# A change to a kernel

A Trainium2 kernel in raw Bass. Each change is traced through the code before it is run; then its result is given, and at the end why.

## The inputs

From the reference program:

~~~python
kernel_name = 'mk_early_fusion_d2_tok_img1024_r4_232fd7'
~~~

The reference program's inputs, by name, type and shape:

~~~text
x: float32 [16, 3, 96, 96]
txt: float32 [16, 128, 256]
L0_tok_cls_token: float32 [1, 1, 256]
L0_tok_cls_pos_embedding: float32 [1, 1, 256]
L0_tok_ln1_g: float32 [768]
L0_tok_ln1_b: float32 [768]
L0_tok_W: float32 [768, 256]
L0_tok_bias: float32 [256]
L0_tok_ln2_g: float32 [256]
L0_tok_ln2_b: float32 [256]
L0_attn_wq: float32 [256, 256]
L0_attn_wk_a: float32 [64, 256]
L0_attn_wk_b: float32 [256, 64]
L0_attn_wv_a: float32 [64, 256]
L0_attn_wv_b: float32 [256, 64]
L0_attn_wo: float32 [256, 256]
L0_ffn_w_red: float32 [256, 16]
L0_ffn_wg: float32 [8, 16]
L0_ffn_w1: float32 [8, 256, 1024]
L0_ffn_b1: float32 [8, 1024]
L0_ffn_w2: float32 [8, 1024, 256]
L0_ffn_b2: float32 [8, 256]
L1_attn_Wqk: float32 [256, 128]
L1_attn_bqk: float32 [128]
L1_attn_gamma: float32 [2, 128]
L1_attn_beta: float32 [2, 128]
L1_attn_Wv: float32 [256, 256]
L1_attn_bv: float32 [256]
L1_attn_rel_emb: float32 [32, 1]
L1_ffn_router_w: float32 [256, 8]
L1_ffn_router_b: float32 [8]
L1_ffn_w1: float32 [8, 256, 1024]
L1_ffn_b1: float32 [8, 1024]
L1_ffn_w2: float32 [8, 1024, 256]
L1_ffn_b2: float32 [8, 256]
~~~

## The kernel

This version passes the check below. Parts that the changes do not touch are left out, as marked.

~~~python
import math
from contextlib import ExitStack
import numpy as np
import concourse.bass as bass
from concourse import mybir
ALU = mybir.AluOpType
ACT = mybir.ActivationFunctionType
AX = mybir.AxisListType
F32 = mybir.dt.float32
F16 = mybir.dt.float16
F32R = mybir.dt.float32r
BF16 = mybir.dt.bfloat16
I32 = mybir.dt.int32
EPS = 1e-5
B, D = 16, 256
# ... lines 16 to 18 left out
TOK = B * SEQ
TP, NT = 120, 22
PT, NPT = 2 * NPATCH, B // 2
KP = PATCH // 128
GROUPS = (range(0, 5), range(5, 11), range(11, 16), range(16, 22))
DK = D // 128
NH, HD = 16, 16
# ... lines 26 to 29 left out
NU = NH // 2
OW = HD + 1
E, F, GD = 8, 1024, 16
FK = F // 128
# ... lines 34 to 37 left out
TOPK = 512
class Mem:
    pass
def tokenise(nc, sem, m, d):
    with ExitStack() as ctx:
# ... lines 43 to 53 left out
        cls = sb("cls_rows", [B, 2, D])
# ... lines 55 to 65 left out
        small_in, w_in = sem("tok_small_in"), sem("tok_w_in")
        eps_set, zero_set = sem("tok_eps_set"), sem("zero_set")
        st1_done, mv1_done, std1_done, rstd1_done = (sem(n) for n in ("st1", "mv1", "std1", "rstd1"))
        xn_ready, xp_ready, xg_ready, xT_ready, y_ready, tok_ready = (
            sem(n) for n in ("xn_ready", "xp_ready", "xg_ready", "xT_ready", "y_ready", "tok_ready"))
# ... lines 71 to 80 left out
        in_first = [g for g, ts in enumerate(GROUPS) if ts.stop * TP <= B // 2 * SEQ]
        in_second = [g for g in range(len(GROUPS)) if g not in in_first]
        with nc.Block() as block:
            @block.sync
            def _(sp):
# ... lines 86 to 93 left out
                for n, name in enumerate(("cls", "cls_pos")):
                    sp.dma_start(cls[:, n, :], d[name].to_broadcast([B, D])).then_inc(small_in, 16)
                sp.dma_start(w[:], d["tok_w"].rearrange("(c p) n -> p c n", p=128)).then_inc(w_in, 16)
# ... lines 97 to 118 left out
            def _(pe):
                def turn(j):
# ... lines 121 to 128 left out
                turn(0)
                turn(1)
                pe.wait_ge(w_in, 16)
                for j in range(NPT):
                    if j + 2 < NPT:
                        turn(j + 2)
# ... lines 135 to 140 left out
                    last.then_inc(y_ready, 1)
            @block.gpsimd
            def _(pool):
# ... lines 144 to 147 left out
                for j in range(NPT):
                    pool.wait_ge(xg_ready, j + 1)
                    if j >= 2:
                        pool.wait_ge(y_ready, j - 1)
# ... lines 152 to 171 left out
            def _(dve):
# ... lines 173 to 192 left out
                def project(j):
                    dve.wait_ge(y_ready, j + 1)
# ... lines 195 to 238 left out
def normalise(nc, sem, m, tag, source=None, source_pe=None, use_pe=None, on_sync=None, on_pool=None):
    with ExitStack() as ctx:
# ... lines 241 to 252 left out
        with nc.Block() as block:
# ... lines 254 to 291 left out
            def _(pe):
# ... lines 293 to 295 left out
                def turn(t):
# ... lines 297 to 309 left out
                for g in range(last_group + 1):
                    ahead = list(GROUPS[g + 2]) if g + 2 <= last_group else []
                    for n, t in enumerate(GROUPS[g]):
                        turn(t)
# ... lines 314 to 321 left out
            def _(act):
# ... lines 323 to 326 left out
                def keep(g):
                    for t in GROUPS[g]:
                        act.wait_ge(xp_ready, t + 1)
                        act.copy(m.xT[:, :, t * TP:(t + 1) * TP],
# ... lines 331 to 337 left out
def attend0(nc, sem, m):
    with ExitStack() as ctx:
# ... lines 340 to 345 left out
        v = sb("v", [128, 2, NU, 3, 4 * OW])
        vr = sb("v_rem", [3 * REM, 2, NU, 4, OW])
# ... lines 348 to 353 left out
        o = sb("o", [128, 2, 2, NU, HD])
        names = ("v_blank qd_blank ones lat_ps lat_sb q_ps q_sb k_ps k_sb kd_ready qd_ready v_ps v_sb s_ready max_ready "
                 "exps_done pT_ready pT_sb o_ready recip_ready o_norm oT_ready oT_done").split()
        (v_blank, qd_blank, ones, lat_ps, lat_sb, q_ps, q_sb, k_ps, k_sb, kd_ready, qd_ready, v_ps, v_sb, s_ready, max_ready,
         exps_done, pT_ready, pT_sb, o_ready, recip_ready, o_norm, oT_ready, oT_done) = (sem("a0_" + n) for n in names)
        ps = m.ps
        S, T, O, QB, KB = 0, 2, 4, 6, 7
        LOOPS = (B - 2) // 2
        def turns(eng, step):
            step(0, 0, True, False)
            with eng.Fori(0, LOOPS) as i:
                step(i * 2 + 1, 1, False, False)
                step(i * 2 + 2, 0, False, False)
            step(B - 1, 1, False, True)
        with nc.Block() as block:
            @block.tensor
            def _(pe):
# ... lines 371 to 373 left out
                        last = pe.matmul(ps[:, KB, 0:SEQ], m.wlat[:, c, :], m.xT[:, c, bass.ds(t * SEQ, SEQ)],
                                         start=(c == 0), stop=(c == DK - 1))
                    last.then_inc(lat_ps, 1)
                def project_q(t):
                    for n in range(DK):
                        for c in range(DK):
                            last = pe.matmul(ps[:, QB, n * SEQ:(n + 1) * SEQ], m.wq[:, c, n * 128:(n + 1) * 128],
                                             m.xT[:, c, bass.ds(t * SEQ, SEQ)], start=(c == 0), stop=(c == DK - 1))
                    last.then_inc(q_ps, 1)
                def project_k(t):
                    pe.wait_ge(lat_sb, t + 1)
                    for n in range(DK):
                        last = pe.matmul(ps[:, KB, n * SEQ:(n + 1) * SEQ], m.wkb[0:LAT, n * 128:(n + 1) * 128],
                                         lat[0:LAT, :], start=True, stop=True)
                    last.then_inc(k_ps, 1)
                def project_v(t):
                    pe.wait_ge(q_sb, t + 1)
                    pe.wait_ge(lat_sb, t + 1)
                    pe.matmul(ps[:, QB, 0:D], lat[LAT:128, 0:MAIN], m.wvb[LAT:128, :], start=True, stop=True)
                    pe.matmul(ps[0:3 * REM, QB, D:2 * D], lat3[LAT:128].rearrange("p t r -> p (t r)"),
                              m.wvb[LAT:128, :], start=True, stop=True).then_inc(v_ps, 1)
                def scores(t, n, u):
                    if u == 0:
                        pe.wait_ge(kd_ready, t + 1)
                        pe.wait_ge(qd_ready, t + 1)
                    pe.wait_ge(exps_done, t * NU + u + 1)
                    c, pr = u // 4, u % 4
                    pe.matmul(ps[:, S + u % 2, 0:2 * SEQ], q[:, n, c, 0:MAIN],
                              kd[:, n, c, 2 * pr:2 * pr + 2].rearrange("p h t -> p (h t)"), start=True, stop=True)
                    pe.matmul(ps[:, S + u % 2, 2 * SEQ:3 * SEQ], qd[:, n, c, pr].rearrange("p a t -> p (a t)"),
                              k[:, n, c, :], start=True, stop=True).then_inc(s_ready, 1)
                def turn_probs(g, n):
                    pe.wait_ge(exps_done, g + 3)
                    for s in range(3):
                        pe.transpose(ps[:, T + n, s * 128:(s + 1) * 128], p[:, n, 0:MAIN, s], m.ident[:])
                    pe.transpose(ps[0:3 * REM, T + n, 384:512], p[:, n, MAIN:SEQ, :].rearrange("p t s -> p (t s)"),
                                 m.ident[:]).then_inc(pT_ready, 1)
                def weigh_values(t, n, u):
                    bank, at = O + u // 4, (u % 4) * 4 * OW
                    if u == 0:
                        pe.wait_ge(v_sb, t + 1)
                    if u % 4 == 0:
                        pe.wait_ge(o_norm, t * 2 + u // 4 + 1)
                    pe.wait_ge(pT_sb, t * NU + u + 1)
                    out = ps[:, bank, at:at + 4 * OW]
                    for s in range(3):
                        pe.matmul(out, pT[:, u % 2, s * 128:(s + 1) * 128], v[:, n, u, s, :],
                                  start=(u % 4 == 0 and s == 0), stop=False, skip_group_check=True)
                    last = pe.matmul(out, pT[0:3 * REM, u % 2, 384:512], vr[:, n, u].rearrange("p a w -> p (a w)"),
                                     start=False, stop=True, skip_group_check=True)
                    if u % 4 == 3:
                        last.then_inc(o_ready, 1)
                def turn_out(t):
                    pe.wait_ge(o_norm, t * 2 + 4)
                    for s in range(2):
                        for ab in range(2):
                            last = pe.transpose(ps[:, KB, (2 * s + ab) * 128:(2 * s + ab + 1) * 128],
                                                o[:, s, ab].rearrange("p u w -> p (u w)"), m.ident[:])
                    last.then_inc(oT_ready, 1)
# ... lines 433 to 447 stand in the diff
                            if u == 1:
                                pe.wait_ge(v_sb, t + 1)
                                project_q(t + 1)
                            if u == 2:
                                project_k(t + 1)
                            if u == 3:
                                project_v(t + 1)
                project_latents(0)
                project_q(0)
# ... lines 457 to 464 stand in the diff
            def _(dve):
                dve.memset(v[:], 0.0).then_inc(v_blank, 1)
                dve.memset(ps[:, S:S + 4, :], 0.0)
                dve.wait_ge(v_blank, 1)
                for n in range(2):
                    for s, blk in ((0, 0), (1, 1), (2, 2), (2, 3)):
                        c = blk * OW + HD
                        dve.memset(v[:, n, :, s, c:c + 1], 1.0)
                    dve.tensor_copy(vr[:, n, :, :, HD], m.rem_mask[0:3 * REM, :].unsqueeze(1)
                                    .to_broadcast([3 * REM, NU, 4])).then_inc(ones, 1)
                def keep_k(t, n):
                    dve.wait_ge(k_ps, t + 1)
                    dve.tensor_copy(k[:, n], ps[:, KB, 0:DK * SEQ].rearrange("p (c t) -> p c t", c=DK)).then_inc(k_sb, 1)
                def keep_v(t, n):
                    dve.wait_ge(v_ps, t + 1)
                    vps = ps[:, QB, 0:D].rearrange("p (u a w) -> p u a w", u=NU, a=2)
                    rps = ps[0:3 * REM, QB, D:2 * D].rearrange("p (u a w) -> p u a w", u=NU, a=2)
                    vb = v[:, n].rearrange("p u s (a w) -> p u s a w", a=4)
                    for ab in range(2):
                        dve.tensor_copy(vb[:, :, ab, ab, 0:HD], vps[:, :, ab])
                    dve.tensor_copy(vb[:, :, 2, 2:4, 0:HD], vps)
                    for s in range(2):
                        last = dve.tensor_tensor(
                            vr[:, n, :, 2 * s:2 * s + 2, 0:HD], rps,
                            m.rem_mask[0:3 * REM, 2 * s:2 * s + 2].unsqueeze(1).unsqueeze(3)
                            .to_broadcast([3 * REM, NU, 2, HD]), ALU.mult)
                    last.then_inc(v_sb, 1)
                def normalise_out(t, half):
                    out = ps[:, O + half, 0:16 * OW].rearrange("p (u a w) -> p u a w", u=4, a=4)
                    dve.wait_ge(o_ready, t * 2 + half + 1)
                    dve.reciprocal(rs[:, half], out[:, :, :, HD]).then_inc(recip_ready, 1)
                    dve.wait_ge(recip_ready, t * 2 + half + 1)
                    dve.tensor_tensor(o[:].rearrange("p s a u w -> p u (s a) w")[:, 4 * half:4 * half + 4],
                                      out[:, :, :, 0:HD],
                                      rs[:, half].unsqueeze(3).to_broadcast([128, 4, 4, HD]), ALU.mult)\
                       .then_inc(o_norm, 1)
                def keep_probs(g, n):
                    dve.wait_ge(pT_ready, g + 1)
                    dve.tensor_copy(pT[:, n], ps[:, T + n, :]).then_inc(pT_sb, 1)
                def step(t, n, first, last):
                    for u in range(NU):
                        dve.wait_ge(s_ready, t * NU + u + 1)
                        dve.tensor_reduce(nmax[:, u % 2, :], ps[:, S + u % 2, 0:3 * SEQ]
                                          .rearrange("p (s t) -> p s t", s=3), AX.X, ALU.max, negate=True)\
                           .then_inc(max_ready, 1)
                        if not (first and u == 0):
                            keep_probs(t * NU + u - 1, (u - 1) % 2)
                        if u == 1 and not first:
                            normalise_out(t - 1, 1)
                        if u == 5:
                            normalise_out(t, 0)
                        if not last:
                            if u == 2:
                                keep_k(t + 1, 1 - n)
                            if u == 3:
                                keep_v(t + 1, 1 - n)
                dve.wait_ge(ones, 2)
                keep_k(0, 0)
                keep_v(0, 0)
                turns(dve, step)
                keep_probs(B * NU - 1, 1)
                normalise_out(B - 1, 1)
            @block.gpsimd
            def _(pool):
                pool.memset(qd[:], 0.0).then_inc(qd_blank, 1)
                pool.wait_ge(qd_blank, 1)
                def split_heads(t, n):
                    mask = m.head_mask[:]
                    pool.wait_ge(k_sb, t + 1)
                    for c in range(DK):
                        last = pool.tensor_tensor(kd[:, n, c], k[:, n, c].unsqueeze(1).to_broadcast([128, 8, SEQ]),
                                                  mask.unsqueeze(2).to_broadcast([128, 8, SEQ]), ALU.mult)
                    last.then_inc(kd_ready, 1)
                    pool.wait_ge(q_sb, t + 1)
                    for c in range(DK):
                        last = pool.tensor_tensor(
                            qd[:, n, c, :, :, 0:REM].rearrange("p u a t -> p (u a) t"),
                            q[:, n, c, MAIN:SEQ].unsqueeze(1).to_broadcast([128, 8, REM]),
                            mask.unsqueeze(2).to_broadcast([128, 8, REM]), ALU.mult)
                    last.then_inc(qd_ready, 1)
                with pool.Fori(0, B // 2) as i:
                    for n in range(2):
                        split_heads(i * 2 + n, n)
            @block.scalar
            def _(act):
                act.sem_inc(exps_done, 2)
                act.sem_inc(o_norm, 2)
                act.sem_inc(oT_done, 2)
                def keep_latents(t):
                    act.wait_ge(lat_ps, t + 1)
                    act.copy(lat[:], ps[:, KB, 0:SEQ])
                    act.copy(lat3[LAT:128], ps[LAT:128, KB, MAIN:SEQ].unsqueeze(2).to_broadcast([LAT, REM, 3]))\
                       .then_inc(lat_sb, 1)
                def keep_q(t, n):
                    act.wait_ge(q_ps, t + 1)
                    act.copy(q[:, n], ps[:, QB, 0:DK * SEQ].rearrange("p (c t) -> p c t", c=DK)).then_inc(q_sb, 1)
                def out_back(t):
                    act.wait_ge(oT_ready, t + 1)
                    act.copy(m.xT[:, :, bass.ds(t * SEQ, MAIN)],
                             ps[:, KB, 0:256].rearrange("p (a t) -> p a t", a=2))
                    for ab in range(2):
                        c0 = 256 + ab * (128 + REM_B)
                        last = act.copy(m.xT[:, ab, bass.ds(t * SEQ + MAIN, REM)], ps[:, KB, c0:c0 + REM])
                    last.then_inc(oT_done, 1)
                def step(t, n, first, last):
                    for u in range(NU):
                        act.wait_ge(max_ready, t * NU + u + 1)
                        for s in range(3):
                            x = act.activation(p[:, u % 2, :, s], ps[:, S + u % 2, s * SEQ:(s + 1) * SEQ], ACT.Exp,
                                               bias=nmax[:, u % 2, s:s + 1])
                        x.then_inc(exps_done, 1)
                        if u == 0 and not last:
                            keep_latents(t + 1)
                        if u == 1 and not last:
                            keep_q(t + 1, 1 - n)
                        if u == 6 and not first:
                            out_back(t - 1)
                keep_latents(0)
                keep_q(0, 0)
                turns(act, step)
                out_back(B - 1)
def project0_and_norm(nc, sem, m, d):
    y_ready = sem("wo_ready")
    ps = m.ps
    def on_sync(sp, h_ready, xn_ready):
        sp.dma_start(m.w_red[:], d["w_red"].rearrange("(c p) n -> p c n", p=128)).then_inc(m.w_red_in, 16)
        sp.wait_ge(m.zero_out, 16)
        for e in range(E):
            sp.dma_start(m.w2[:, e], d["w2"][e].rearrange("(c p) n -> p c n", p=128)).then_inc(m.expert_in, 16)
    def source_pe(pe, t, h_ready):
        if t >= 2:
            pe.wait_ge(h_ready, t - 1)
        for c in range(DK):
            last = pe.matmul(ps[0:TP, t % 2, 0:D], m.xT[:, c, t * TP:(t + 1) * TP], m.wo[:, c, :],
                             start=(c == 0), stop=(c == DK - 1))
        last.then_inc(y_ready, 1)
    def source(dve, t, h_ready):
        dve.wait_ge(y_ready, t + 1)
        dve.tensor_tensor(m.h[:, t, :], m.h[:, t, :], ps[0:TP, t % 2, 0:D], ALU.add).then_inc(h_ready, 1)
    def use_pe(pe, t):
        if t == 0:
            pe.wait_ge(m.w_red_in, 16)
        for c in range(DK):
            pe.matmul(ps[0:TP, RB, t * GD:(t + 1) * GD], m.xT[:, c, t * TP:(t + 1) * TP], m.w_red[:, c, :],
                      start=(c == 0), stop=(c == DK - 1))
    normalise(nc, sem, m, "_1", source, source_pe, use_pe, on_sync)
def combine0_and_norm(nc, sem, m):
    gathered = [sem(f"c0_gathered_{g}") for g in range(len(GROUPS))]
    def on_pool(pool):
        for g, tiles in enumerate(GROUPS):
            for t in tiles:
                pool.indirect_dma_start(m.back[:, t, :], None, m.ys,
                                        bass.IndirectOffsetOnAxis(m.slot[:, t:t + 1], 0)).then_inc(gathered[g], 16)
    def source(dve, t, h_ready):
        g = next(g for g, tiles in enumerate(GROUPS) if t in tiles)
        if t == GROUPS[g].start:
            dve.wait_ge(gathered[g], 16 * len(GROUPS[g]))
        dve.scalar_tensor_tensor(m.h[:, t, :], m.back[:, t, :], m.gate[:, t:t + 1], m.h[:, t, :],
                                 ALU.mult, ALU.add).then_inc(h_ready, 1)
    normalise(nc, sem, m, "_2", source=source, on_pool=on_pool)
def norm_and_router1(nc, sem, m, d, out):
    def on_sync(sp, h_ready, xn_ready):
        sp.dma_start(m.rw[:], d["router_w"].rearrange("(c p) n -> p c n", p=128)).then_inc(m.router_in, 16)
        sp.dma_start(m.rb[:], d["router_b"].to_broadcast([TP, E])).then_inc(m.router_in, 16)
        sp.dma_start(out.rearrange("(t p) d -> p t d", p=TP), m.h[:]).then_inc(m.rows_out, 16)
        for tiles in GROUPS:
            sp.wait_ge(xn_ready, tiles.stop)
            sp.dma_start(m.xrows.rearrange("(t p) d -> p t d", p=TP)[:, tiles.start:tiles.stop],
                         m.xn[:, tiles.start:tiles.stop]).then_inc(m.rows_out, 16)
    def use_pe(pe, t):
        if t == 0:
            pe.wait_ge(m.router_in, 32)
        for c in range(DK):
            pe.matmul(ps[0:TP, RB, t * E:(t + 1) * E], m.xT[:, c, t * TP:(t + 1) * TP], m.rw[:, c, :],
                      start=(c == 0), stop=(c == DK - 1))
    ps = m.ps
    normalise(nc, sem, m, "_3", use_pe=use_pe, on_sync=on_sync)
def build(nc, d, out):
    with ExitStack() as ctx:
# ... lines 644 to 671 left out
        with ExitStack() as layer0:
# ... lines 673 to 675 left out
            with ExitStack() as attn:
# ... lines 677 to 683 left out
                with ExitStack() as first:
                    m.wq_swap = sb("wq_swap", [128, DK, D], into=first)
                    m.wkb_swap = sb("wkb_swap", [128, D], into=first)
                    m.rot_cos = sb("rot_cos", [128, 2, D], into=first)
                    m.rot_sin = sb("rot_sin", [128, 2, D], into=first)
# ... lines 689 to 701 left out
            m.w2 = sb("w2", [128, E, FK, D], into=layer0)
# ... lines 703 to 714 left out
        m.ring2 = sb("expert_w2", [128, 2, FK, D])
# ... lines 716 to 727 left out
def route0(nc, sem, m, d):
    with ExitStack() as ctx:
# ... lines 730 to 744 left out
        before = tmp("before", [TP, TP])
# ... lines 746 to 750 left out
        first = tmp("first_max", [TP, NT])
# ... lines 752 to 767 left out
        step, exps, slots_ready, scattered = sem("r0_step"), sem("r0_exps"), sem("r0_slots"), sem("r0_scattered")
        ps = m.ps
        with nc.Block() as block:
            @block.sync
            def _(sp):
                loads = [(wg[:], d["wg"]),
# ... lines 774 to 777 left out
                for dst, src in loads:
# ... lines 779 to 803 left out
            def _(act):
                act.wait_ge(wgsum, 1)
                act.activation(wgs[:, 1:2], wgs[:, 0:1], ACT.Sqrt).then_inc(wgrt, 1)
                act.copy(red[:], ps[0:TP, RB, 0:NT * GD]).then_inc(red_sb, 1)
                act.wait_ge(red_ps, 1)
                act.copy(redT[:], ps[:, 1, 0:3 * TP].rearrange("p (g t) -> p g t", g=3)).then_inc(red_sb, 1)
# ... lines 810 to 812 left out
            def _(dve):
# ... lines 814 to 841 left out
                dve.tensor_reduce(first[:], eq[:], AX.X, ALU.min).then_inc(step, 1)
                dve.wait_ge(step, 5)
                dve.tensor_tensor(oh[:], over(first[:]), i8, ALU.is_equal).then_inc(step, 1)
# ... lines 845 to 891 left out
def experts0(nc, sem, m, d):
    with ExitStack() as ctx:
        def tmp(name, shape, dt=F32):
            return ctx.enter_context(nc.sbuf_tensor(name, shape, dt))
        b1T = tmp("b1T", [128, E * FK])
# ... lines 897 to 901 left out
        hT = tmp("e0_hT", [128, FK, SLOT])
        y = tmp("e0_y", [128, 2, D])
        x_in, y_out = [sem("e0_x_in_0"), sem("e0_x_in_1")], sem("e0_y_out")
        xp_ready, xT_ready, u_ready, u_sb, up_ready, hT_ready, y_ready, y_sb = (
# ... lines 906 to 914 left out
        with nc.Block() as block:
# ... lines 916 to 926 left out
            def _(pe):
                w1f = m.w1[:].rearrange("p e c f -> p (e c f)")
                w2f = m.w2[:].rearrange("p e c f -> p (e c f)")
                def turn_x(j, n, loads):
                    pe.wait_ge(x_in[n], loads * 16)
# ... lines 932 to 951 left out
                def down(j, n):
# ... lines 953 to 955 left out
                    for c in range(FK):
                        last = pe.matmul(ps[:, YB + n, 0:D], hT[:, c, :],
                                         w2f[:, bass.ds(e * (FK * D) + c * D, D)],
                                         start=(c == 0), stop=(c == FK - 1))
                    last.then_inc(y_ready, 1)
                def step(j, n, loads, more):
                    up(j, n)
                    down(j - 1, 1 - n)
                    if more:
                        turn_x(j + 1, 1 - n, loads)
# ... lines 966 to 977 left out
            def _(act):
                act.sem_inc(y_sb, 2)
                act.wait_ge(b_in, 32)
                def tile(j):
                    e = expert_of(act, j)
                    for f in range(2):
                        act.wait_ge(up_ready, j * 2 + f + 1)
                        for c in range(4):
                            last = act.activation(hT[:, f * 4 + c, :], ps[:, TB + f, c * 128:(c + 1) * 128],
                                                  ACT.Gelu, bias=b1T[:, bass.ds(e * FK + f * 4 + c, 1)])
# ... lines 988 to 992 left out
            def _(dve):
# ... lines 994 to 1001 left out
                def finish(j, n, stored):
                    e = expert_of(dve, j)
                    dve.wait_ge(y_ready, j + 1)
# ... lines 1005 to 1033 left out
def attend1(nc, sem, m, d):
    with ExitStack() as ctx:
        def sb(name, shape, dt=F32):
            return ctx.enter_context(nc.sbuf_tensor(name, shape, dt))
        PAIRS = B // 2
# ... lines 1039 to 1059 left out
        names = ("w_in zero rel_wide rel_ps rel_sb rel_out bias_in bias_sc x_rem qk_ps qk_sb q_sb k_sb v_ps v_sum v_sb "
                 "s_ps y_raw y_zero y_sb recip masked gelu attn o_ps o_sb turned added").split()
        (w_in, zero, rel_wide, rel_ps, rel_sb, rel_out, bias_in, bias_sc, x_rem, qk_ps, qk_sb, q_sb, k_sb, v_ps, v_sum,
# ... lines 1063 to 1072 left out
        with nc.Block() as block:
            @block.sync
            def _(sp):
                loads = [(wqk[:], d["wqk"].rearrange("(c p) n -> p c n", p=128)),
# ... lines 1077 to 1079 left out
                for dst, src in loads:
                    sp.dma_start(dst, src).then_inc(w_in, 16)
# ... lines 1082 to 1094 left out
            def _(pe):
                pe.wait_ge(w_in, 16 * 7)
# ... lines 1097 to 1130 left out
                def weigh_values(p):
                    pe.wait_ge(attn, p + 1)
                    if p >= 2:
                        pe.wait_ge(o_sb, p - 1)
                    for b in range(2):
                        bank = OB + 2 * (p % 2) + b
                        rows = slice(64 * b, 64 * b + REM)
                        for c in range(DK):
                            pe.matmul(ps[:, bank, c * SEQ:(c + 1) * SEQ], v[:, p, b, c * 128:(c + 1) * 128],
                                      at[:, p % 2, b * SEQ:(b + 1) * SEQ], start=True, stop=False, skip_group_check=True)
                            last = pe.matmul(ps[:, bank, c * SEQ + MAIN:(c + 1) * SEQ], v[rows, p, 2, c * 128:(c + 1) * 128],
                                             at[rows, p % 2, PAIR:W], start=False, stop=True, skip_group_check=True)
                    last.then_inc(o_ps, 1)
# ... lines 1144 to 1153 left out
                pe.wait_ge(k_sb, PAIRS)
# ... lines 1155 to 1157 left out
                for p in range(PAIRS):
# ... lines 1159 to 1162 left out
                    if p >= 1:
                        weigh_values(p - 1)
                turn_back(PAIRS - 2)
                weigh_values(PAIRS - 1)
                turn_back(PAIRS - 1)
            @block.gpsimd
            def _(pool):
                pool.memset(xr[:], 0.0).then_inc(zero, 1)
                pool.memset(bias[:], 0.0).then_inc(zero, 1)
                pool.wait_ge(w_in, 16 * 7)
# ... lines 1173 to 1193 left out
            def _(dve):
# ... lines 1195 to 1197 left out
                dve.wait_ge(w_in, 16 * 7)
                for p in range(PAIRS):
# ... lines 1200 to 1202 left out
                    dve.tensor_scalar(k[:, cols], qk[:, n], cst[:, 2:3], cst[:, 4:5], ALU.mult, ALU.add).then_inc(k_sb, 1)
# ... lines 1204 to 1245 left out
            def _(act):
                act.wait_ge(w_in, 16 * 7)
                for p in range(PAIRS):
                    act.wait_ge(qk_ps, p + 1)
                    if p >= 2:
                        act.wait_ge(q_sb, p - 1)
                        act.wait_ge(k_sb, p - 1)
# ... lines 1253 to 1260 left out
                def keep_out(p):
# ... lines 1262 to 1264 left out
                    act.copy(pair, ps[:, bank:bank + 2, 0:2 * SEQ].rearrange("p b (c t) -> p b c t", c=DK))\
# ... lines 1266 to 1279 left out
        step, exps = sem("s1_step"), sem("s1_exps")
# ... lines 1281 to 1315 left out
        before = tmp("before_c1", [TP, TP])
# ... lines 1317 to 1339 left out
        step, tie_ps, pos_ps, hot_ready, hot_used, found_ps = (
            sem("c1_" + n) for n in ("step", "tie_ps", "pos_ps", "hot", "hot_used", "found_ps"))
# ... lines 1342 to 1476 left out
                pe.sem_inc(hot_used, 2)
                with pe.Fori(0, NT // 2) as i:
                    for n in range(2):
                        pe.wait_ge(hot_ready, i * 2 + n + 1)
                        for e in range(E):
                            r = place[:, bass.ds(i * 2 + n, 1), e].rearrange("p a s r -> p (a s r)")
                            last = pe.matmul(ps[:, 6, e * 20:(e + 1) * 20], hot[:, n, e, :], r,
                                             start=False, stop=False, skip_group_check=True)
                        last.then_inc(hot_used, 1)
                pe.matmul(ps[:, 6, 0:E * 20], zeros[:, 0:128], zeros[:, 0:E * 20], start=False, stop=True,
                          skip_group_check=True).then_inc(found_ps, 1)
def experts1(nc, sem, m, d, out):
    with ExitStack() as ctx:
        def tmp(name, shape, dt=F32):
            return ctx.enter_context(nc.sbuf_tensor(name, shape, dt))
        NS = TOPK // 128
        PARTS = ((0, 0), (1, 0), (0, 1))
        WN = DK * F
        CH = WN // NS
        assert WN == FK * D
        b1T = tmp("e1_b1T", [128, E, FK])
        b2 = tmp("e1_b2", [128, E, D])
        xT = tmp("e1_xT", [128, 2, DK, TOPK], F32R)
        h = tmp("e1_h", [128, 2, TOPK])
        ysum = tmp("e1_ysum", [128, 2, D])
        x, y = (m.xT[:].rearrange("p c t -> p (c t)")[:, a * 2 * NS * D:(a + 1) * 2 * NS * D]
                .rearrange("p (n s k) -> p n s k", n=2, s=NS) for a in range(2))
        raw = [[w[:, n].rearrange("p c f -> p (c f)") for n in range(2)] for w in (m.ring1, m.ring2)]
        ws = [tmp(f"e1_w{w}_parts", [128, 2, 2, WN], F32R) for w in (1, 2)]
        hT = [tmp(f"e1_hT_{part}", [128, FK, TOPK], F32R) for part in ("high", "low")]
        b_in, x_in = sem("e1_b_in"), [sem("e1_x_in_0"), sem("e1_x_in_1")]
        names = "w_high w_low xp xT xT_high hidden h_high h_low y_ready ysum y_sb added".split()
        w_high, w_low, xp_ready, xT_ready, xT_high, h_ready, h_high, h_low, y_ready, ysum_ready, y_sb, added = (
            sem("e1_" + n) for n in names)
        ps = m.ps
        HB, XB, YB = 0, 4, 6
        w_in = m.ring_in
        def turns(eng, step, loops):
            with eng.Fori(0, loops) as i:
                step(i * 2, 0, i, False)
                step(i * 2 + 1, 1, i, False)
            for e in range(2 * loops, E):
                step(e, e % 2, e // 2, e == E - 1)
        with nc.Block() as block:
            @block.sync
            def _(sp):
                sp.dma_start(b1T[:], d["b1T_1"]).then_inc(b_in, 16)
                sp.dma_start(b2[:], d["b2_1"].unsqueeze(0).to_broadcast([128, E, D])).then_inc(b_in, 16)
                with sp.Fori(0, E // 2 - 1) as i:
                    for n in range(2):
                        sp.wait_ge(w_low, i * 4 * NS + (n + 1) * 2 * NS)
                        sp.dma_start(m.ring1[:, n:n + 1], d["w1_1"].rearrange("e (c p) f -> p e c f", p=128)
                                     [:, bass.ds(i * 2 + n + 2, 1)]).then_inc(w_in[n], 16)
                        sp.dma_start(m.ring2[:, n:n + 1], d["w2_1"].rearrange("e (c p) f -> p e c f", p=128)
                                     [:, bass.ds(i * 2 + n + 2, 1)]).then_inc(w_in[n], 16)
            @block.gpsimd
            def _(pool):
                def gather(e):
                    for s in range(NS):
# ... lines 1536 to 1549 stand in the diff
                    for s in range(NS):
                        pool.wait_ge(y_sb, e * NS + s + 1)
                        c = e * NS + s
# ... lines 1553 to 1565 stand in the diff
                add_rows(E - 1)
                pool.wait_ge(added, 16 * NS * E)
            @block.tensor
            def _(pe):
                w1 = ws[0][:].rearrange("p n s (c f) -> p n s c f", c=DK)
                w2 = ws[1][:].rearrange("p n s (c f) -> p n s c f", c=FK)
                def turn_x(e, n, loads):
                    pe.wait_ge(x_in[n], loads * (16 * NS))
                    pe.wait_ge(xT_ready, e * 2 + 2)
                    for c in range(DK):
                        for s in range(NS):
                            last = pe.transpose(ps[:, XB + c, s * 128:(s + 1) * 128],
                                                x[:, n, s, c * 128:(c + 1) * 128], m.ident[:])
                        last.then_inc(xp_ready, 1)
                def step(e, n, turn, last_expert):
                    pe.wait_ge(w_low, e * 2 * NS + NS)
                    pe.wait_ge(xT_ready, e * 2 + 4)
                    for f in range(FK):
                        pe.wait_ge(h_high, e * FK + f + 1)
                        for k, (a, b) in enumerate(PARTS):
                            for c in range(DK):
                                last = pe.matmul(ps[:, HB + f % 4, :], w1[:, n, a, c, f * 128:(f + 1) * 128], xT[:, b, c, :],
                                                 start=(k == c == 0), stop=(k == 2 and c == DK - 1))
                        last.then_inc(h_ready, 1)
# ... lines 1590 to 1599 stand in the diff
                        last.then_inc(y_ready, 1)
                turn_x(0, 0, 1)
                turns(pe, step, E // 2 - 1)
            @block.scalar
# ... lines 1604 to 1609 stand in the diff
                        act.wait_ge(h_low, e * FK + f + 1)
# ... lines 1611 to 1617 stand in the diff
                dve.sem_inc(xT_ready, 2)
                dve.sem_inc(h_low, 2)
                dve.wait_ge(b_in, 32)
                def weights_low(e, n, w, j):
                    a = j * CH
                    dve.wait_ge(w_high, e * NS + (2 * w + j // 2 + 1))
                    dve.tensor_tensor(ws[w][:, n, 1, a:a + CH], raw[w][n][:, a:a + CH],
                                      ws[w][:, n, 0, a:a + CH].bitcast(F32), ALU.subtract).then_inc(w_low, 1)
                def split_x(e):
                    for c in range(DK):
                        dve.wait_ge(xp_ready, e * 2 + c + 1)
                        dve.tensor_copy(xT[:, 0, c, :], ps[:, XB + c, :]).then_inc(xT_high, 1)
                        dve.wait_ge(xT_high, e * 2 + c + 1)
                        dve.tensor_tensor(xT[:, 1, c, :], ps[:, XB + c, :], xT[:, 0, c, :].bitcast(F32), ALU.subtract)\
# ... lines 1632 to 1645 stand in the diff
                        dve.wait_ge(ysum_ready, e * NS + s + 3)
                        if s == 0:
# ... lines 1648 to 1657 stand in the diff
    f32 = np.float32
    g = {n: np.asarray(a) for n, a in inputs.items()}
    x = g["x"].reshape(B, 3, HP, 16, HP, 16).transpose(0, 2, 4, 3, 5, 1).reshape(B * NPATCH, PATCH)
    inv = (1.0 / 10000.0 ** (np.arange(0, HD, 2, dtype=f32) / f32(HD))).astype(f32)
    ang = np.repeat(np.arange(NH, dtype=f32)[:, None] * inv[None, :], 2, 1).reshape(-1)
    sign = np.where(np.arange(D) % 2, 1, -1)
    scale = np.array([[0.25], [1.0]], f32)
    cos, sin = (np.cos(ang) * scale).astype(f32), (np.sin(ang) * sign * scale).astype(f32)
    swap = np.arange(D) ^ 1
    rem_mask = np.zeros((128, 4), f32)
    rem_mask[0:3 * REM:3, 0] = 1
    rem_mask[1:3 * REM:3, 1] = 1
    rem_mask[2:3 * REM:3, 2:4] = 1
    head_mask = (np.arange(128)[:, None] // HD == np.arange(8)[None]).astype(f32)
    o_order = np.concatenate([(2 * u + ab) * HD + np.arange(HD) for ab in range(2) for u in range(NU)])
    yy, xx = np.meshgrid(np.arange(HP), np.arange(HP), indexing="ij")
    omega = (1.0 / 10000.0 ** (np.arange(D // 4, dtype=f32) / f32(D // 4 - 1))).astype(f32)
    yy, xx = yy.reshape(-1, 1).astype(f32) * omega, xx.reshape(-1, 1).astype(f32) * omega
    pos = np.concatenate([np.sin(xx), np.cos(xx), np.sin(yy), np.cos(yy)], 1).astype(f32)
    n = np.maximum(np.arange(512) - (SEQ - 1), 0)
    large = 16 + (np.log(np.maximum(n, 1).astype(f32) / 16) / math.log(128 / 16) * 16).astype(np.int32)
    bucket = np.where(n < 16, n, np.minimum(large, 31))
    buckets = (np.arange(32)[:, None] == bucket[None, :]).astype(f32)
    j, i = np.arange(128)[:, None], np.arange(SEQ)[None, :]
    main, rem = j <= i, (j[:, :1] % 64 <= i[:, :REM]) & (j % 64 < REM)
    mask1 = np.concatenate([main, main, rem], 1).astype(f32)
    def gb(a):
        return a.reshape(KP, 128).T
    d = {
        "patches": x, "txt": g["txt"], "ident": np.eye(128, dtype=f32),
        "ln1_gb": np.stack([gb(g["L0_tok_ln1_g"]), gb(g["L0_tok_ln1_b"])], 1),
        "tok_bias": g["L0_tok_bias"][None], "ln2_g": g["L0_tok_ln2_g"][None], "ln2_b": g["L0_tok_ln2_b"][None],
        "pos": np.concatenate([pos, pos], 0), "cls": g["L0_tok_cls_token"][0],
        "cls_pos": g["L0_tok_cls_pos_embedding"][0], "tok_w": g["L0_tok_W"],
        "wq": g["L0_attn_wq"].T, "wq_swap": g["L0_attn_wq"][swap].T,
        "wlat": np.concatenate([g["L0_attn_wk_a"].T, g["L0_attn_wv_a"].T], 1),
        "wkb": g["L0_attn_wk_b"].T, "wkb_swap": g["L0_attn_wk_b"][swap].T, "head_mask": head_mask,
        "wvb": g["L0_attn_wv_b"].T, "wo": g["L0_attn_wo"].T[o_order],
        "rot_cos": cos, "rot_sin": sin, "rem_mask": rem_mask,
        "w1": g["L0_ffn_w1"], "w2": g["L0_ffn_w2"], "w_red": g["L0_ffn_w_red"], "wg": g["L0_ffn_wg"],
        "b1T": g["L0_ffn_b1"].reshape(E, FK, 128).transpose(2, 0, 1).reshape(128, E * FK), "b2": g["L0_ffn_b2"],
        "iota8": (np.arange(E, dtype=f32) - E)[None], "rows128": (np.arange(21, dtype=f32) * 128)[None],
        "tiles_j": np.arange(SLOT_TILES, dtype=f32)[None],
        "keep": np.tile(np.arange(NT) > 0, (E, 1)).astype(f32),
        "spread16": np.tile(np.eye(GD, dtype=f32), (1, 8)),
        "diag_mask": np.repeat(np.eye(8, dtype=f32), GD, 0)[:, :, None] * np.ones((1, 1, E), f32),
        "before": np.triu(np.ones((TP, TP), f32), 1),
        "wqk": g["L1_attn_Wqk"], "wv": g["L1_attn_Wv"], "bv": g["L1_attn_bv"][None],
        "a1_cst": np.stack([g["L1_attn_bqk"], *g["L1_attn_gamma"], *g["L1_attn_beta"]], 1),
        "rel_emb": g["L1_attn_rel_emb"], "buckets": buckets, "mask1": mask1,
        "router_w": g["L1_ffn_router_w"], "router_b": g["L1_ffn_router_b"][None],
        "bits": np.tile((np.arange(1, 4) << np.arange(28, -1, -2)[:, None]).astype(np.int32), (TP, 1, 1)),
        "tile_row": np.stack(np.broadcast_arrays(np.arange(NT)[None], np.arange(TP)[:, None]), 2).astype(f32),
        "iota128": np.arange(128).astype(np.float16)[None],
        "b1T_1": g["L1_ffn_b1"].reshape(E, FK, 128).transpose(2, 0, 1), "b2_1": g["L1_ffn_b2"],
        "w1_1": g["L1_ffn_w1"], "w2_1": g["L1_ffn_w2"],
    }
    return {n: np.ascontiguousarray(a) for n, a in d.items()}
def kernel(**inputs):
    import concourse.bacc as _bacc
# ... lines 1718 to 1725 left out
    return r.results[0]["out"].reshape(B, SEQ, D)
~~~

## The check

Each version is built for the chip and then run in the instruction-level simulator with its race detector on. The run must end, and the outputs must be finite and agree with the reference within bounds. A version can fail by a data race, a semaphore race, a deadlock, NaN or inf, wrong values, a read of memory that it has not written, or a refusal by the build. The simulator fills memory that was never written with NaN and refuses most reads of bytes that still belong to an earlier tile.

## Change 1, to the kernel above

~~~diff
--- before.py
+++ after.py
@@ -433,15 +433,15 @@
                 def step(t, n, first, last):
                     for u in range(NU):
                         scores(t, n, u)
+                        if u >= 2:
+                            weigh_values(t, n, u - 2)
+                        elif not first:
+                            weigh_values(t - 1, 1 - n, u + 6)
                         if not (first and u == 0):
                             turn_probs(t * NU + u - 1, (u - 1) % 2)
                         if u == 5 and not first:
                             pe.wait_ge(k_sb, t + 1 if last else t + 2)
                             turn_out(t - 1)
-                        if u >= 2:
-                            weigh_values(t, n, u - 2)
-                        elif not first:
-                            weigh_values(t - 1, 1 - n, u + 6)
                         if not last:
                             if u == 0:
                                 project_latents(t + 1)
@@ -457,8 +457,8 @@
                 project_k(0)
                 project_v(0)
                 turns(pe, step)
+                weigh_values(B - 1, 1, NU - 2)
                 turn_probs(B * NU - 1, 1)
-                weigh_values(B - 1, 1, NU - 2)
                 weigh_values(B - 1, 1, NU - 1)
                 turn_out(B - 1)
             @block.vector
@@ -1536,14 +1536,6 @@
                         c = e * NS + s
                         pool.indirect_dma_start(x[:, e % 2, s, :], None, m.xrows,
                                                 bass.IndirectOffsetOnAxis(m.row1[:, c:c + 1], 0)).then_inc(x_in[e % 2], 16)
-                def split_weights(e):
-                    pool.wait_ge(w_in[e % 2], 32 * (e // 2 + 1))
-                    if e >= 2:
-                        pool.wait_ge(y_ready, (e - 1) * NS)
-                    for w in range(2):
-                        for a in range(0, WN, 2 * CH):
-                            pool.tensor_copy(ws[w][:, e % 2, 0, a:a + 2 * CH], raw[w][e % 2][:, a:a + 2 * CH])\
-                                .then_inc(w_high, 1)
                 def add_rows(e):
                     if e >= 1:
                         pool.wait_ge(added, 16 * NS * e)
@@ -1553,13 +1545,10 @@
                         pool.indirect_dma_start(out, bass.IndirectOffsetOnAxis(m.row1[:, c:c + 1], 0),
                                                 y[:, e % 2, s, :], None, compute_op=ALU.add).then_inc(added, 16)
                 gather(0)
-                split_weights(0)
                 gather(1)
                 for e in range(E):
                     if e >= 1:
                         add_rows(e - 1)
-                    if e + 1 < E:
-                        split_weights(e + 1)
                     if e + 2 < E:
                         pool.wait_ge(xp_ready, 2 * (e + 1))
                         gather(e + 2)
@@ -1590,10 +1579,11 @@
                     if not last_expert:
                         turn_x(e + 1, 1 - n, turn + 1 + n)
                     pe.wait_ge(w_low, e * 2 * NS + 2 * NS)
-                    pe.wait_ge(h_low, e * FK + FK + 2)
                     for s in range(NS):
                         pe.wait_ge(ysum_ready, e * NS + s + 1)
                         for f in range(FK):
+                            if s == 0:
+                                pe.wait_ge(h_low, e * FK + f + 3)
                             for k, (a, b) in enumerate(PARTS):
                                 last = pe.matmul(ps[:, YB + s % 2, 0:D], hT[a][:, f, s * 128:(s + 1) * 128],
                                                  w2[:, n, b, f, :], start=(f == k == 0), stop=(f == FK - 1 and k == 2))
@@ -1604,6 +1594,11 @@
             def _(act):
                 act.sem_inc(h_high, 4)
                 act.wait_ge(b_in, 32)
+                def weights_high(e, n, loads):
+                    act.wait_ge(w_in[n], loads * 32)
+                    for w in range(2):
+                        for a in range(0, WN, 2 * CH):
+                            act.copy(ws[w][:, n, 0, a:a + 2 * CH], raw[w][n][:, a:a + 2 * CH]).then_inc(w_high, 1)
                 def step(e, n, turn, last_expert):
                     for f in range(FK):
                         act.wait_ge(h_ready, e * FK + f + 1)
@@ -1611,7 +1606,10 @@
                         bias = b1T[:, bass.ds(e, 1), f]
                         act.activation(h[:, f % 2, :], ps[:, HB + f % 4, :], ACT.Relu, bias=bias)
                         act.activation(hT[0][:, f, :], ps[:, HB + f % 4, :], ACT.Relu, bias=bias).then_inc(h_high, 1)
-                turns(act, step, E // 2)
+                    if not last_expert:
+                        weights_high(e + 1, 1 - n, turn + 1 + n)
+                weights_high(0, 0, 1)
+                turns(act, step, E // 2 - 1)
             @block.vector
             def _(dve):
                 dve.sem_inc(ysum_ready, 2)
@@ -1632,14 +1630,16 @@
                            .then_inc(xT_ready, 1)
                 def step(e, n, turn, last_expert):
                     for f in range(FK):
+                        if f < NS:
+                            weights_low(e, n, 1, f)
                         dve.wait_ge(h_high, e * FK + f + 5)
                         dve.tensor_tensor(hT[1][:, f, :], h[:, f % 2, :], hT[0][:, f, :].bitcast(F32), ALU.subtract)\
                            .then_inc(h_low, 1)
-                        if f >= FK - NS and not last_expert:
-                            weights_low(e + 1, 1 - n, 0, f - (FK - NS))
                     if not last_expert:
                         split_x(e + 1)
                     for s in range(NS):
+                        if not last_expert:
+                            weights_low(e + 1, 1 - n, 0, s)
                         dve.wait_ge(y_ready, e * NS + s + 1)
                         dve.tensor_tensor(ysum[:, s % 2:s % 2 + 1], ps[:, YB + s % 2, 0:D].unsqueeze(1),
                                           b2[:, bass.ds(e, 1)], ALU.add).then_inc(ysum_ready, 1)
@@ -1648,10 +1648,8 @@
                             dve.wait_ge(added, turn * (32 * NS))
                         dve.tensor_scalar(y[:, n, s, :], ysum[:, s % 2, :], m.gate1[:, bass.ds(e * NS + s, 1)],
                                           None, ALU.mult).then_inc(y_sb, 1)
-                        if not last_expert:
-                            weights_low(e + 1, 1 - n, 1, s)
-                for j in range(2 * NS):
-                    weights_low(0, 0, j // NS, j % NS)
+                for j in range(NS):
+                    weights_low(0, 0, 0, j)
                 split_x(0)
                 turns(dve, step, E // 2 - 1)
 def layouts(inputs):
~~~

### Trace

1. Hunks in order.
- attend0 PE `step`: `weigh_values` (banks 4/5, `pT`, `v`, `vr`, semaphores `pT_sb`, `o_ready`) moves ahead of `turn_probs` (banks 2/3, `p`, `pT_ready`) and `turn_out` (bank 7, `o`, `oT_ready`).
- attend0 PE tail: `weigh_values(B - 1, 1, NU - 2)` moves ahead of the last `turn_probs`.
- experts1 pool: `split_weights` is removed with its `w_in` and `y_ready` waits.
- experts1 PE: the `h_low` wait is split per `f`.
- experts1 ACT: `weights_high` is added, writing `ws[..., 0]` and incrementing `w_high`; the trip count of `turns` changes.
- experts1 DVE: `weights_low` for w=1 moves to the start of its own step, w=0 moves into the s loop, and the preamble shrinks to NS parts.

2. `pT` and probability banks. Let g = t*NU+u. PE step g now runs scores(g), weigh(g-2), turn_probs(g-1).
weigh(g-2) waits `pT_sb` g-1, supplied by `keep_probs(g-2)`. That needs `pT_ready` g-1 from turn_probs(g-2), issued in PE step g-1. No cycle: for g=2, turn_probs(0) is in step 1.
turn_probs(g-1) overwrites the bank last used by g-3. weigh(g-3) in step g-1 already waited `pT_sb` g-2, so `keep_probs(g-3)` has read it.
`keep_probs(g-1)` overwrites the `pT` slot read by weigh(g-3), which precedes turn_probs(g-1) on PE. Matmuls complete in program order, so `pT_ready` covers it.

3. `p` slots. exps(g) on ACT waits `max_ready` g+1, hence `s_ready` from scores(g). turn_probs(g-2) sits in PE step g-1, before scores(g), so its read is finished. The tail keeps the same chain: weigh(126), turn_probs(127), weigh(127).

4. Does `turn_out(t - 1)` still read `o` before DVE rewrites it? `o = sb("o", [128, 2, 2, NU, HD])` has no slot index for t.
Its readers are the four transposes `o[:, s, ab].rearrange("p u w -> p (u w)")`, each over all eight u.
Its writer is `normalise_out(t, half)`, on u range `4 * half:4 * half + 4`. So half 0 of token set t overwrites u 0..3 that turn_out(t-1) reads.

5. Take t=1, u=5. The old PE order was scores(13), turn_probs(12), turn_out(0), weigh_values(1, 1, 3).
Since u-2=3 gives `u % 4 == 3`, that last call performs `last.then_inc(o_ready, 1)`, raising `o_ready` to 3. DVE `normalise_out(1, 0)` waits `o_ready, t * 2 + half + 1` = 3, so the increment followed turn_out(0)'s reads.
The new PE order is scores(13), weigh_values(1, 1, 3) with `o_ready` to 3, turn_probs(12), turn_out(0). The increment now precedes the reads.

6. Does another wait protect the write? DVE at u=5 waits `s_ready` 14 (scores(13), before turn_out). It then runs `keep_probs(12)` on `pT_ready` 13 (turn_probs(12), also before turn_out), then waits `o_ready` 3 and its own `recip_ready` 3. It never waits on `oT_ready` or `oT_done`, and `out_back` is on ACT at u=6.
From the other side, `turn_out(0)` waits `o_norm` 4: the initial 2 plus the two halves of t=0. The preceding `k_sb` 3 comes from `keep_k(2)` at DVE u=2. Neither concerns `normalise_out(1, 0)`, which brings `o_norm` to 5.
So PE transposes reading `o` and the DVE `tensor_tensor` writing `o` are unordered both ways. If the write lands early, half of token set 0 is also replaced.

7. Recurrence. t=1 and t=2 are the Fori body's first trip; middle trips have the same order, and t=15 runs the tail step with `k_sb` wait 16. Each has turn_out(t-1) behind the increment for (t,0). Only t=0 lacks it. The half 1 write waits `o_ready` 2t+2, from weigh at PE u=1 of the next t, well after turn_out(t-1), so it is ordered.

8. experts1 `w_high` and ring. FK=8, NS=4. Each expert gets two ACT copies per weight, four in all. DVE waits `e * NS + (2 * w + j // 2 + 1)`: for e=0 these are 1,1,2,2 then 3,3,4,4, which matches.
ACT loads: e=0 calls weights_high(1, 1, 1), wait 32; e=1 calls (2, 0, 2), wait 64; e=6 calls (7, 1, 4), wait 128. The printed sync loop reloads after `w_low` 8 for slot 0 and 16 for slot 1, totals reached once both weights of experts 0 and 1 are split, so after ACT's copies too.

9. `ws` reuse without the removed `y_ready` wait. ACT copies expert e+1 after all of expert e's `h_ready`. PE issues those matmuls after expert e-1's down projection, whose completion order frees the slot. DVE's low part follows `w_high`, so it is covered too.

10. Order of `w_low` is w0(0) to 4, w1(0) to 8, w0(1) to 12. PE waits 4, 8, 12, in agreement. The split `h_low` waits are 3..10 for e=0, over an initial 2, so each `f` is ready before its read.
On progress, ACT copies e+1 after its last `h_low` wait, DVE has posted those by then, and turn_x(e+1) precedes the PE waits on `ysum_ready`. No cycle shows. For e=7 the copy is skipped; the w1 part needs `w_high` 32, and 8*4=32 are made.

11. Legality of the new copy. It goes F32 SBUF to F32R SBUF on ScalarE, which reads and writes SBUF; no PSUM or partition issue appears.

12. Weighing. experts1 appears ordered. The fault met first is in attend0: `o_ready` for (t,0) is posted before turn_out(t-1) has read `o`, with no alternative ordering, from t=1 onward. Wrong values are possible from the same overlap, but the missing order exists on every schedule. The forecast is a data race on `o` between TensorE and VectorE.

Verdict before the run: it fails with a data race (chance of passing: 3 in 100).

### Result

The version failed with a data race.

~~~text
RaceCondition: Single-core race (core 0)
WRITE(o) without proper synchronization with prior op READ(o) which is PE instruction #299, but this WRITE is only synchronized with PE instructions through #298.
Prior Instruction I-992 :  PE Matmult wait:S[a0_o_norm]>=R[PE_tmp_989] out=[dt.float32@psum_set+3584:[[4096, 128], [1, 128]]] in=[dt.float32@ident_set:[[128, 128], [1, 128]], dt.float32@o_set:[[512, 128], [1, 128]]] start_tensor_calc=True stop_tensor_calc=True is_transpose=True tile_size=(128, 128) tile_position=(0, 0) 
Current Instruction I-1476 : DVE TensorTensor wait:S[a0_recip_ready]>=R[DVE_tmp_1471] out=[dt.float32@o_set:[[512, 128], [16, 4], [128, 4], [1, 16]]] in=[dt.float32@psum_set+2048:[[4096, 128], [17, 16], [1, 16]], dt.float32@recip_sum_set:[[32, 128], [1, 16], [0, 16]]] op=AluOpType.mult  update:S[a0_o_norm]++1
~~~

## Trying a fix

Step 5 found it. READ(o), PE #299, output at psum_set+3584 (7*512, bank KB), is turn_out's first transpose. The WRITE, I-1476, is normalise_out's half 0 multiply, ordered only through #298. The repair must put turn_out before weigh_values posts o_ready; turn_probs may stay behind.

~~~diff
--- before.py
+++ after.py
@@ -434,4 +434,7 @@
                     for u in range(NU):
                         scores(t, n, u)
+                        if u == 5 and not first:
+                            pe.wait_ge(k_sb, t + 1 if last else t + 2)
+                            turn_out(t - 1)
                         if u >= 2:
                             weigh_values(t, n, u - 2)
@@ -440,7 +443,4 @@
                         if not (first and u == 0):
                             turn_probs(t * NU + u - 1, (u - 1) % 2)
-                        if u == 5 and not first:
-                            pe.wait_ge(k_sb, t + 1 if last else t + 2)
-                            turn_out(t - 1)
                         if not last:
                             if u == 0:
~~~

The o_ready increment for (t,0) now follows all four reads of o, so normalise_out(t, 0) is ordered behind them. The waits of turn_out are met earlier: o_norm at DVE u=1, k_sb at u=2, so no cycle arises, and bank KB is free by then. weigh_values still precedes turn_probs. The remaining risk is a fault in experts1 that the first race hid; its slots and counts trace as ordered. Chance of passing: 88 in 100.

The patched version passed the check.

The run confirms that this order passes, with the experts1 hunks kept; nothing ran on a chip. The patch cures the fault. It gives up one part of the reordering: at u = 5 `weigh_values(t, n, 3)` again queues behind `turn_out(t - 1)`. "The repair must put turn_out before weigh_values posts o_ready" is too strong: a DVE wait on `oT_ready` before the half 0 write would also order it. No hunk was tested alone.

## Why change 1 failed

The deciding rule, that a write must be ordered after the earlier read, is in the message. A semaphore orders only what its increment follows. In the passing kernel the `o_ready` increment of `weigh_values(t, n, 3)` stood behind `turn_out(t - 1)`, and PE matmuls complete in program order (the Trainium skill's TensorE page), so it covered the reads of `o`. The skill's overview calls unsynchronised access by independent engines a real hazard.

On a chip, the transposes could pick up the next set's values (not run).

The trace in hindsight. The forecast was right. Steps 4 to 6 decided it: `o` has no t index, and none of the DVE's waits covers the reads of `turn_out(t - 1)`.

One reason in step 7 does not hold for every t: "from weigh at PE u=1 of the next t" fails for t = 15. There `o_ready` 32 comes from the tail call `weigh_values(B - 1, 1, NU - 1)`; the conclusion stands.

The other counts recompute. The patched version keeps the experts1 changes that steps 8 to 11 cleared, which settles those doubts for the check, though not for the chip.

To carry over. When a producer's call moves earlier on one engine, list what its semaphore increment used to cover, including reads of an unslotted buffer that another engine overwrites after waiting on it.
